# Splitting the per-tile routing stage of the first phase into separately scheduled transpose, low-part, logits and copy-out steps

A Trainium2 kernel in raw Bass, reviewed for correctness before it was run.

## The reference

~~~python
import numpy as np
import jax
import jax.numpy as jnp
def _softmax(x, axis=-1):
    return jax.nn.softmax(x, axis=axis)
def _gelu(x):
    return jax.nn.gelu(x, approximate=True)
def _silu(x):
    return jax.nn.silu(x)
def _sigmoid(x):
    return jax.nn.sigmoid(x)
def _layernorm(x, axis=-1, eps=1e-05):
    m = jnp.mean(x, axis=axis, keepdims=True)
    v = jnp.var(x, axis=axis, keepdims=True)
    return (x - m) / jnp.sqrt(v + eps)
def _scatter_add(tgt, idx, src, axis=0):
    return tgt.at[idx].add(src)
def _segment_sum(src, seg, n):
    return jax.ops.segment_sum(src, seg, n)
kernel_name = 'mk_xattn_ffn_d1_seqx_r8_b32f87'
def setup_inputs(seed: int=0):
    np.random.seed(seed)
    _w = jnp.asarray
    def _rec_inputs():
        import jax
        import jax.numpy as jnp
        _rk = jax.random.key(seed)
        x = 0.000341 + 1 * jax.random.normal(jax.random.fold_in(_rk, 1), (16, 128, 256), jnp.float32)
        _lenS = 128 - jax.random.randint(jax.random.fold_in(_rk, 7), (16,), 0, max(1, 128 // 4) + 1, jnp.int32)
        _lenS2 = 128 - jax.random.randint(jax.random.fold_in(_rk, 8), (16,), 0, max(1, 128 // 4) + 1, jnp.int32)
        _ctx_2048P = jax.random.normal(jax.random.fold_in(_rk, 11), (16, 16, 256), jnp.float32)
        _ctx_2048c = jax.random.dirichlet(jax.random.fold_in(_rk, 511), 0.3 * jnp.ones((16,), jnp.float32), (16, 128))
        _ctx_2048t = jnp.einsum('bsk,bkd->bsd', _ctx_2048c, _ctx_2048P)
        _ctx_2048t = _ctx_2048t * jax.lax.rsqrt(jnp.mean(jnp.square(_ctx_2048t)) + 1e-12) * 0.953939
        ctx_2048 = -1.47943e-05 + 1.00017 * (_ctx_2048t + 0.3 * jax.random.normal(jax.random.fold_in(_rk, 611), (16, 128, 256), jnp.float32))
        return (x, ctx_2048)
    x, ctx_2048 = _rec_inputs()
    def _L0_xattn_setup():
        import jax, jax.numpy as jnp
        import numpy as np
        def _wkv(time_decay, time_first, k, v):
            w = -jnp.exp(time_decay)
            u = time_first
            B, T, C = k.shape
            aa = jnp.zeros((B, C), dtype=k.dtype)
            bb = jnp.zeros((B, C), dtype=k.dtype)
            pp = jnp.full((B, C), -1e+38, dtype=k.dtype)
            def step(carry, kv_t):
                aa, bb, pp = carry
                kt, vt = kv_t
                ww = u + kt
                q = jnp.maximum(pp, ww)
                e1 = jnp.exp(pp - q)
                e2 = jnp.exp(ww - q)
                y_t = (e1 * aa + e2 * vt) / (e1 * bb + e2)
                ww2 = pp + w
                q2 = jnp.maximum(ww2, kt)
                e1b = jnp.exp(ww2 - q2)
                e2b = jnp.exp(kt - q2)
                new_carry = (e1b * aa + e2b * vt, e1b * bb + e2b, q2)
                return (new_carry, y_t)
            ks = jnp.transpose(k, (1, 0, 2))
            vs = jnp.transpose(v, (1, 0, 2))
            _, ys = jax.lax.scan(step, (aa, bb, pp), (ks, vs))
            return jnp.transpose(ys, (1, 0, 2))
        key = jax.random.key(seed)
        k1, k2, k3, k4 = jax.random.split(key, 4)
        B, T, C = (8, 128, 256)
        return {'batch_size': B, 'seq_len': T, 'embedding_dim': C, 'time_decay': jax.random.normal(k1, (C,), dtype=jnp.float32), 'time_first': jax.random.normal(k2, (C,), dtype=jnp.float32), 'k': jax.random.normal(k3, (B, T, C), dtype=jnp.float32), 'v': jax.random.normal(k4, (B, T, C), dtype=jnp.float32)}
    _L0_xattn_all = _L0_xattn_setup()
    _L0_xattn_in = {k: v for k, v in _L0_xattn_all.items() if k in ('time_decay', 'time_first')}
    del _L0_xattn_all
    def _L0_ffn_setup():
        import jax, jax.numpy as jnp
        import numpy as np
        DIM = 256
        INTER = 176
        E = 16
        TOPK = 4
        G = 4
        TOPK_G = 2
        N_SHARED = 2
        SHARED_INTER = N_SHARED * INTER
        ROUTE_SCALE = 1.0
        def _moe_forward(x, Wg, W1, W3, W2, Ws1, Ws3, Ws2):
            B, S, D = x.shape
            xt = x.reshape(-1, D)
            T = xt.shape[0]
            scores = jax.nn.softmax(xt @ Wg.T, axis=-1)
            sg = scores.reshape(T, G, E // G)
            group_scores = sg.max(axis=-1)
            gidx = jax.lax.top_k(group_scores, TOPK_G)[1]
            gmask = jax.nn.one_hot(gidx, G, dtype=jnp.float32).sum(axis=1) > 0
            masked = jnp.where(gmask[:, :, None], sg, -jnp.inf).reshape(T, E)
            topi = jax.lax.top_k(masked, TOPK)[1]
            weights = jnp.take_along_axis(scores, topi, axis=1) * ROUTE_SCALE
            combine = jnp.zeros((T, E), xt.dtype).at[jnp.arange(T)[:, None], topi].add(weights)
            h = jax.nn.silu(jnp.einsum('td,eid->eti', xt, W1)) * jnp.einsum('td,eid->eti', xt, W3)
            expert_out = jnp.einsum('eti,edi->etd', h, W2)
            y = jnp.einsum('etd,te->td', expert_out, combine)
            z = jax.nn.silu(xt @ Ws1.T) * (xt @ Ws3.T) @ Ws2.T
            return (y + z).reshape(B, S, D)
        key = jax.random.key(seed)
        ks = jax.random.split(key, 8)
        s = 0.02
        x = jax.random.normal(ks[0], (1, 256, DIM), dtype=jnp.float32)
        Wg = jax.random.normal(ks[1], (E, DIM), dtype=jnp.float32) * s
        W1 = jax.random.normal(ks[2], (E, INTER, DIM), dtype=jnp.float32) * s
        W3 = jax.random.normal(ks[3], (E, INTER, DIM), dtype=jnp.float32) * s
        W2 = jax.random.normal(ks[4], (E, DIM, INTER), dtype=jnp.float32) * s
        Ws1 = jax.random.normal(ks[5], (SHARED_INTER, DIM), dtype=jnp.float32) * s
        Ws3 = jax.random.normal(ks[6], (SHARED_INTER, DIM), dtype=jnp.float32) * s
        Ws2 = jax.random.normal(ks[7], (DIM, SHARED_INTER), dtype=jnp.float32) * s
        return {'x': x, 'Wg': Wg, 'W1': W1, 'W3': W3, 'W2': W2, 'Ws1': Ws1, 'Ws3': Ws3, 'Ws2': Ws2}
    _L0_ffn_all = _L0_ffn_setup()
    _L0_ffn_in = {k: v for k, v in _L0_ffn_all.items() if k in ('Wg', 'W1', 'W3', 'W2', 'Ws1', 'Ws3', 'Ws2')}
    del _L0_ffn_all
    return {'x': x, 'ctx_2048': ctx_2048, 'L0_xattn_time_decay': _L0_xattn_in['time_decay'], 'L0_xattn_time_first': _L0_xattn_in['time_first'], 'L0_ffn_Wg': _L0_ffn_in['Wg'], 'L0_ffn_W1': _L0_ffn_in['W1'], 'L0_ffn_W3': _L0_ffn_in['W3'], 'L0_ffn_W2': _L0_ffn_in['W2'], 'L0_ffn_Ws1': _L0_ffn_in['Ws1'], 'L0_ffn_Ws3': _L0_ffn_in['Ws3'], 'L0_ffn_Ws2': _L0_ffn_in['Ws2']}
def reference(x, ctx_2048, L0_xattn_time_decay, L0_xattn_time_first, L0_ffn_Wg, L0_ffn_W1, L0_ffn_W3, L0_ffn_W2, L0_ffn_Ws1, L0_ffn_Ws3, L0_ffn_Ws2):
    import jax
    import jax.numpy as jnp
    def _L0_xattn_ref(batch_size, seq_len, embedding_dim, time_decay, time_first, k, v):
        import jax, jax.numpy as jnp
        import numpy as np
        def _wkv(time_decay, time_first, k, v):
            w = -jnp.exp(time_decay)
            u = time_first
            B, T, C = k.shape
            aa = jnp.zeros((B, C), dtype=k.dtype)
            bb = jnp.zeros((B, C), dtype=k.dtype)
            pp = jnp.full((B, C), -1e+38, dtype=k.dtype)
            def step(carry, kv_t):
                aa, bb, pp = carry
                kt, vt = kv_t
                ww = u + kt
                q = jnp.maximum(pp, ww)
                e1 = jnp.exp(pp - q)
                e2 = jnp.exp(ww - q)
                y_t = (e1 * aa + e2 * vt) / (e1 * bb + e2)
                ww2 = pp + w
                q2 = jnp.maximum(ww2, kt)
                e1b = jnp.exp(ww2 - q2)
                e2b = jnp.exp(kt - q2)
                new_carry = (e1b * aa + e2b * vt, e1b * bb + e2b, q2)
                return (new_carry, y_t)
            ks = jnp.transpose(k, (1, 0, 2))
            vs = jnp.transpose(v, (1, 0, 2))
            _, ys = jax.lax.scan(step, (aa, bb, pp), (ks, vs))
            return jnp.transpose(ys, (1, 0, 2))
        assert seq_len <= 128
        return _wkv(time_decay, time_first, k, v)
    def _L0_ffn_ref(x, Wg, W1, W3, W2, Ws1, Ws3, Ws2):
        import jax, jax.numpy as jnp
        import numpy as np
        DIM = 256
        INTER = 176
        E = 16
        TOPK = 4
        G = 4
        TOPK_G = 2
        N_SHARED = 2
        SHARED_INTER = N_SHARED * INTER
        ROUTE_SCALE = 1.0
        def _moe_forward(x, Wg, W1, W3, W2, Ws1, Ws3, Ws2):
            B, S, D = x.shape
            xt = x.reshape(-1, D)
            T = xt.shape[0]
            scores = jax.nn.softmax(xt @ Wg.T, axis=-1)
            sg = scores.reshape(T, G, E // G)
            group_scores = sg.max(axis=-1)
            gidx = jax.lax.top_k(group_scores, TOPK_G)[1]
            gmask = jax.nn.one_hot(gidx, G, dtype=jnp.float32).sum(axis=1) > 0
            masked = jnp.where(gmask[:, :, None], sg, -jnp.inf).reshape(T, E)
            topi = jax.lax.top_k(masked, TOPK)[1]
            weights = jnp.take_along_axis(scores, topi, axis=1) * ROUTE_SCALE
            combine = jnp.zeros((T, E), xt.dtype).at[jnp.arange(T)[:, None], topi].add(weights)
            h = jax.nn.silu(jnp.einsum('td,eid->eti', xt, W1)) * jnp.einsum('td,eid->eti', xt, W3)
            expert_out = jnp.einsum('eti,edi->etd', h, W2)
            y = jnp.einsum('etd,te->td', expert_out, combine)
            z = jax.nn.silu(xt @ Ws1.T) * (xt @ Ws3.T) @ Ws2.T
            return (y + z).reshape(B, S, D)
        return _moe_forward(x, Wg, W1, W3, W2, Ws1, Ws3, Ws2)
    x = x + _L0_xattn_ref(16, 128, 256, L0_xattn_time_decay, L0_xattn_time_first, _layernorm(x, axis=-1), ctx_2048)
    x = x + _L0_ffn_ref(_layernorm(x, axis=-1), L0_ffn_Wg, L0_ffn_W1, L0_ffn_W3, L0_ffn_W2, L0_ffn_Ws1, L0_ffn_Ws3, L0_ffn_Ws2)
    return x
_drawn_inputs = setup_inputs
def setup_inputs(seed=0):
    import zlib
    import numpy as np
    out = dict(_drawn_inputs(seed))
    spreads = {}
    factors = {'L0_ffn_Wg': 8.0,
     'L0_ffn_W1': 8.0,
     'L0_ffn_W3': 8.0,
     'L0_ffn_W2': 8.0,
     'L0_ffn_Ws1': 3.623,
     'L0_ffn_Ws3': 3.579,
     'L0_ffn_Ws2': 3.575}
    for name, (base, spread) in spreads.items():
        noise = np.random.default_rng([zlib.crc32(name.encode()), seed]).standard_normal(out[name].shape)
        drawn = base * np.exp(spread * noise) if base else spread * noise
        out[name] = jnp.asarray(drawn.astype(out[name].dtype))
    for name, factor in factors.items():
        out[name] = (out[name] * factor).astype(out[name].dtype)
    return out
~~~

## The kernel before

This version passed the check below.

Parts that the change does not touch are left out, as marked.

~~~python
from contextlib import ExitStack
import numpy as np
import concourse.bass as bass
from concourse import mybir
ALU = mybir.AluOpType
ACT = mybir.ActivationFunctionType
AX = mybir.AxisListType
F32 = mybir.dt.float32
F32R = mybir.dt.float32r
BF16 = mybir.dt.bfloat16
F16 = mybir.dt.float16
I32 = mybir.dt.int32
U32 = mybir.dt.uint32
P = 128
NB = 16
C = 256
NT = NB * P
E = 16
NS = 2
NG, GS = 4, 4
TOP, TOP_G = 4, 2
I = 176
IH = I // 2
GB = 4
G = NB // GB
N = GB * P
BLK = NT * TOP // P + E - 1
BW = BLK + 1
LATE = 9
LAST = 3
NEG = -1e38
EPS = 1e-5
PAD = 100000.0
def ds(start, size):
    return bass.ds(start, size)
def xattn_moe_kernel(nc, x, ctx, decay, first, wg, w13, w2, out):
    xhat_dram = nc.dram_tensor("xhat_rows", [NT, C], F32, kind="Internal").ap()
    pair_dram = nc.dram_tensor("pair_rows", [TOP * NT, C], F32, kind="Internal").ap()
# ... lines 39 to 42 left out
    with ExitStack() as stack:
# ... lines 44 to 51 left out
        SL = NS + E
# ... lines 53 to 121 left out
        RING = 16
# ... lines 123 to 162 left out
        mask_bf = place("mask_bf", [P, NB * E], BF16, t4)
        assert t1[0] <= here[0] + SL * 4 * I * 4 and t2[0] <= at_lo13[0] + SL * 4 * I * 4
        assert t3[0] <= at_hi2[0] + SL * 2 * C * 4 and t4[0] <= at_lo2[0] + SL * 2 * C * 4, (t3, t4)
        pairs_in = place("pairs_in", [P, TOP, NB, C], F32, [here[0]])
        pk = [stack.enter_context(nc.psum_tensor(f"bank{i}", [P, 512], F32)) for i in range(8)]
        def sem(name):
            return stack.enter_context(nc.semaphore(name))
        def need(eng, s, count):
            if not isinstance(count, int) or count > 0:
                eng.wait_ge(s, count)
        x_loaded = [sem(f"x_loaded{i}") for i in range(3)]
        ctx_loaded = [sem(f"ctx_loaded{i}") for i in range(2)]
        small_loaded = sem("small_loaded")
        CHUNKS = [(0, 2), (2, 5), (5, SL - LATE), (SL - LATE, SL - LAST), (SL - LAST, SL)]
# ... lines 177 to 191 left out
        wkv_ready, yT_ready, x1_ready = sem("wkv_ready"), sem("yT_ready"), sem("x1_ready")
        xhat_ready = sem("xhat_ready")
        FF = {}
        for kind in ("s", "r"):
            for what in ("xT_ready", "xhi_ready", "xlo_ready", "h13_ready", "silu_ready", "h_ready", "hT_ready",
                         "hhi_ready", "hlo_ready", "y_ready"):
                FF[kind, what] = sem(f"{kind}_{what}")
        logits_ready, logits_copied, z_added, gated = sem("logits_ready"), sem("logits_copied"), sem("z_added"), sem("gated")
        wg_split = sem("wg_split")
        whi_ready, wlo_ready, wlo_last = sem("whi_ready"), sem("wlo_ready"), sem("wlo_last")
        vstep = sem("vstep")
# ... lines 203 to 210 left out
        scattered = [sem(f"scattered{i}") for i in range(2)]
        summed = sem("summed")
        block = stack.enter_context(nc.Block())
        HS = 2 * G
        UNITS = NB * NS
        def f32(ap):
            return ap.bitcast(F32)
        def by_pool(j):
            return j % 3 == 2
        def x_bank(g, b):
            return pk[7] if g < G - 1 else (pk[0], pk[2])[b % 2]
        POOL_TILES = [j for j in range(NB) if by_pool(j)]
        LATE_SPLIT = {"scores": 0, "top": 1, "mask": 2, "ranks": 3, "blocks": 4, "places": 5}
        assert len(LATE_SPLIT) == LATE - LAST
        def first_part():
            done, allowed = [0], [0]
            def units(count):
                for _ in range(count):
                    if done[0] < allowed[0]:
                        yield "ffn", done[0]
                        done[0] += 1
            def router(g, b):
                if b < GB:
                    yield from units(NS * (GB * (g - 1) + b + 1) - done[0])
                yield "router", g, b
                if b:
                    allowed[0] = NS * (GB * g + b)
            yield from [("ln1", 0), ("kt", 0), ("key", 0), ("key", 1), ("max", 0), ("clamp", 0), ("max", 1), ("kv", 0)]
            yield from [("clamp", 1), ("ln1", 1), ("kt", 1), ("kv", 1), ("split", 0)]
            for s in range(HS):
                g, odd, ahead = s // 2, s % 2, s + 2 < HS
                if ahead:
                    yield "key", s + 2
                yield "sums", s
                if s:
                    yield "x1", s - 1
                if g and not odd:
                    yield "ln2", g - 1
                if g and odd:
                    yield from router(g - 1, 1)
                if ahead:
                    yield "max", s + 2
                if s + 1 < SL - LATE:
                    yield "split", s + 1
                if g and not odd:
                    yield "xhat", g - 1
                yield from units(1)
                yield "ratio", s
                if odd and g + 2 < G:
                    yield "ln1", g + 2
                if g and odd:
                    yield from router(g - 1, 2)
                yield from units(1)
                if ahead:
                    yield "clamp", s + 2
                    yield "kv", s + 2
                yield "recip", s
                yield "wkv", s
                if g and odd:
                    yield from router(g - 1, 3)
                if odd and g + 2 < G:
                    yield "kt", g + 2
                yield from units(1)
                if g and not odd:
                    yield from router(g - 1, 0)
                yield from units(1)
                if g and odd:
                    yield from router(g - 1, 4)
            yield "x1", HS - 1
            yield "ln2", G - 1
            yield from units(2)
            yield "xhat", G - 1
            for b in range(GB + 1):
                yield from router(G - 1, b)
            allowed[0] = UNITS + 4
            for part in ("scores", "top", "mask", "ranks", "blocks", "places"):
                yield part,
                yield from units(1 + (part == "scores"))
            for k in range(TOP):
                yield "lists", k
                yield from units(1 + (k == 0))
            yield from units(UNITS)
        order = list(first_part())
        @block.sync
        def _(sp):
            def load_x(g):
                if g >= 3:
                    sp.wait_ge(x1_ready, 2 * (g - 2))
                sp.dma_start(x_in[:, g % 3], x_t[:, g * GB:(g + 1) * GB, :]).then_inc(x_loaded[g % 3], 16)
            def load_ctx(g):
                if g >= 2:
                    sp.wait_ge(kv_ready, 2 * (g - 1))
                sp.dma_start(v_in[:, g % 2], ctx[:, g]).then_inc(ctx_loaded[g % 2], 16)
            def load_weights(n):
                a, b = CHUNKS[n]
# ... lines 306 to 320 left out
            for g in range(G):
                if g == G - 1:
                    sp.wait_ge(yT_ready, HS)
                    load_weights(3)
                sp.wait_ge(xhat_ready, GB * (g + 1))
                sp.dma_start(xhat_t[:, g * GB:(g + 1) * GB, :], xhat[:]).then_inc(xhat_stored, 16)
                if g == 0:
                    load_ctx(3)
# ... lines 329 to 341 left out
        def _(pool):
# ... lines 343 to 365 left out
            pool.wait_ge(pool_const, 1)
            def power(l, g, ready, done):
                pool.wait_ge(ready, g + 1)
                n = step(pool.tensor_scalar(vpe[:], mv[l][:, :, 1], EPS, None, ALU.add))
# ... lines 370 to 374 left out
                pool.wait_ge(pstep, n)
                pool.tensor_scalar(shift[l][:], shift[l][:], -1.0, None, ALU.mult).then_inc(done, 1)
            def split_lo(slot):
                pool.wait_ge(whi_ready, 2 * (slot + 1))
                pool.tensor_tensor(w13_lo[:, slot], w13_raw[:, slot], f32(w13_hi[:, slot]), ALU.subtract).then_inc(wlo_ready, 1)
                pool.tensor_tensor(w2_lo[0:IH, slot], w2_raw[0:IH, slot], f32(w2_hi[0:IH, slot]), ALU.subtract).then_inc(wlo_ready, 1)
            for what, *a in order:
# ... lines 382 to 404 left out
                elif what == "lists":
                    k = a[0]
                    pool.wait_ge(places_ready, 1)
                    for j in range(NB):
# ... lines 409 to 413 left out
                        pool.tensor_scalar(hot_blk[:, n % RING], iota_row[:, 0:BW], blkf[:, at:at + 1], token_1[:, j:j + 1],
                                           ALU.is_equal, ALU.mult).then_inc(hot_pool_ready, 1)
            pool.wait_ge(FF["s", "h13_ready"], UNITS)
            pool.wait_ge(xhat_stored, 16 * G)
            pool.wait_ge(rows_ready, 1)
            def gather(i):
                need(pool, FF["r", "xT_ready"], i - 3)
                pool.indirect_dma_start(g_rows[:, i % 4, :], None, xhat_dram,
                                        bass.IndirectOffsetOnAxis(ap=rows_in[:, i:i + 1].bitcast(U32), axis=0)
                                        ).then_inc(gathered[i % 4], 16)
            AHEAD = 10
            for i in range(AHEAD):
                gather(i)
            for i in range(BLK):
                if i + AHEAD < BLK:
                    gather(i + AHEAD)
                pool.wait_ge(y_staged, i + 1)
                pool.indirect_dma_start(pair_dram, bass.IndirectOffsetOnAxis(ap=rows_out[:, i:i + 1].bitcast(U32), axis=0),
                                        y_rows[:, i % 2, :], None, bounds_check=TOP * NT - 1, oob_is_err=False
                                        ).then_inc(scattered[i % 2], 16)
        HT = pk[6], pk[3]
        YB = pk[7], pk[2]
        def run_blocks(eng, turn, head=None):
            LEAD, END = 7, BLK + 4
            rounds = (BLK - 2 - LEAD) // 4
            def single(i):
                if head:
                    head(None, i)
                turn(i, i % 4, lambda d: 0 <= i - d < BLK, None)
            for i in range(-2, LEAD):
                single(i)
            with eng.Fori(0, rounds) as m:
                if head:
                    head(m, 4 * m + LEAD)
                for u in range(LEAD, LEAD + 4):
                    turn(4 * m + u, u, lambda d: True, m)
            for i in range(LEAD + 4 * rounds, END):
                single(i)
        @block.scalar
        def _(act):
            act.wait_ge(small_loaded, 48)
            act.activation(wneg[:], td[:], ACT.Exp).then_inc(decay_exp, 1)
            act.activation(wg_parts[:, :, 0:E], wg_raw[:], ACT.Copy).then_inc(wg_split, 1)
            def split_hi(slot):
                n = [n for n, (a, b) in enumerate(CHUNKS) if a <= slot < b][0]
                act.wait_ge(w_loaded[n], 32)
                act.activation(w13_hi[:, slot], w13_raw[:, slot], ACT.Copy).then_inc(whi_ready, 1)
                act.activation(w2_hi[0:IH, slot], w2_raw[0:IH, slot], ACT.Copy).then_inc(whi_ready, 1)
            def x_hi_part(kind, i, bank, free):
                act.wait_ge(FF[kind, "xT_ready"], i + 1)
                need(act, FF[kind, "h13_ready"], free)
                act.activation(x_hi[:, i % 2].rearrange("p c t -> p (c t)"), bank[:, 0:2 * P], ACT.Copy
                               ).then_inc(FF[kind, "xhi_ready"], 1)
            def scale_rows(l, b, dst, src, done):
                act.activation(dst, src, ACT.Identity, bias=shift[l][:, b:b + 1], scale=rstd[l][:, b:b + 1]
                               ).then_inc(done, 1)
            for what, *a in order:
                s = a[0] if a else None
                if what == "kt":
                    act.wait_ge(rstd1_ready, s + 1)
                    need(act, kT_ready, 2 * s)
                    for b in range(GB):
                        scale_rows(0, b, k_t[:, b], x_in[:, s % 3, b], kt_ready)
                elif what == "xhat":
                    act.wait_ge(rstd2_ready, s + 1)
                    need(act, xhat_stored, 16 * s)
                    need(act, FF["s", "xT_ready"], GB * s)
                    for b in range(GB):
                        scale_rows(1, b, xhat[:, b], base[:, GB * s + b], xhat_ready)
                elif what == "key":
                    act.wait_ge(kT_ready, s + 1)
                    need(act, d_raw, s - 1)
                    act.activation(k_c[s % 2][:], pk[0][:], ACT.Copy).then_inc(k_ready, 1)
                elif what == "clamp":
                    act.wait_ge(d_ready, s + 1)
                    need(act, kv_used, s - 1)
                    for n, (over, under) in enumerate(((wdec, wneg), (uneg, tf))):
                        h_ = slice(s % 2, s % 2 + 1)
                        act.activation(clamp_pos[s % 2][:, n], wkv_d[:], ACT.Relu, bias=over[:, h_])
                        i = act.activation(clamp_neg[s % 2][:, n], wkv_d[:], ACT.Relu, bias=under[:, h_], scale=-1.0)
                    i.then_inc(clamp_ready, 1)
                    act.wait_ge(clamp_ready, s + 1)
                    act.activation(clamp_pos[s % 2][:], clamp_pos[s % 2][:], ACT.Exp, scale=-1.0).then_inc(exp_ready, 1)
                    act.activation(clamp_neg[s % 2][:], clamp_neg[s % 2][:], ACT.Exp, scale=-1.0).then_inc(exp_ready, 1)
                elif what == "split":
                    split_hi(s)
                elif what == "router":
                    g, b = a
                    if b < GB:
                        t = GB * g + b
                        act.wait_ge(FF["s", "xT_ready"], t + 1)
                        need(act, FF["s", "h13_ready"], 2 * (t - GB + 1))
                        act.activation(s_x_hi[:, b].rearrange("p c t -> p (c t)"), x_bank(g, b)[:, 0:2 * P], ACT.Copy
                                       ).then_inc(FF["s", "xhi_ready"], 1)
                elif what == "ffn":
                    n = s
                    if n < UNITS:
                        act.wait_ge(FF["s", "h13_ready"], n + 1)
                        need(act, FF["s", "hT_ready"], n - 3)
                        act.activation(h[:, n % 4], pk[4 + n % 2][:, 0:I], ACT.Tanh, scale=0.5).then_inc(FF["s", "silu_ready"], 1)
                    w = n - 2
                    if 0 <= w < UNITS:
                        act.wait_ge(FF["s", "hT_ready"], w + 1)
                        need(act, FF["s", "y_ready"], w - 1)
                        act.activation(h_hi[0:IH, w % 2].rearrange("p c t -> p (c t)"), HT[w % 2][0:IH, 0:2 * P],
                                       ACT.Copy).then_inc(FF["s", "hhi_ready"], 1)
                elif what == "scores":
                    act.wait_ge(shifted, 1)
                    act.activation(score[:], masked[:], ACT.Exp).then_inc(scores_exp, 1)
                    act.wait_ge(xhat_stored, 16 * G)
                    act.wait_ge(FF["s", "xT_ready"], NB)
                if what in LATE_SPLIT:
                    split_hi(SL - LATE + LATE_SPLIT[what])
            act.wait_ge(rows_ready, 1)
            for slot in range(SL - LAST, SL):
                split_hi(slot)
            act.activation(logits[:, 0, 0:1], token_1[:, 0:1], ACT.Silu)
            act.wait_ge(FF["s", "y_ready"], UNITS)
            def x_part(i, u):
                act.wait_ge(FF["r", "xT_ready"], i + 1)
                need(act, FF["r", "h13_ready"], i - 1)
                act.activation(x_hi[:, u % 2].rearrange("p c t -> p (c t)"), pk[u % 2][:, 0:2 * P], ACT.Copy
                               ).then_inc(FF["r", "xhi_ready"], 1)
            def turn(i, u, has, m):
                if has(0):
                    act.wait_ge(FF["r", "h13_ready"], i + 1)
                    need(act, FF["r", "hT_ready"], i - 3)
                    act.activation(h[:, u % 4], pk[4 + u % 2][:, 0:I], ACT.Silu).then_inc(FF["r", "silu_ready"], 1)
                if has(-2):
                    x_part(i + 2, u + 2)
                if has(2):
                    act.wait_ge(FF["r", "hT_ready"], i - 1)
                    need(act, FF["r", "y_ready"], i - 3)
                    act.activation(h_hi[0:IH, u % 2].rearrange("p c t -> p (c t)"), HT[u % 2][0:IH, 0:2 * P],
                                   ACT.Copy).then_inc(FF["r", "hhi_ready"], 1)
                if has(4):
                    act.wait_ge(FF["r", "y_ready"], i - 3)
                    need(act, scattered[u % 2], 16 * (i // 2 - 2 if m is None else 2 * m + u // 2 - 2))
                    act.activation(y_rows[:, u % 2], YB[u % 2][:, 0:C], ACT.Copy).then_inc(y_staged, 1)
            run_blocks(act, turn)
        @block.tensor
        def _(pe):
            pe.wait_ge(consts_ready, 7)
            def x_turn(kind, i, bank, rows):
                for c in range(2):
                    t = pe.transpose(bank[:, c * P:(c + 1) * P], rows[:, c * P:(c + 1) * P], ident[:])
                t.then_inc(FF[kind, "xT_ready"], 1)
            def products(out_, left_hi, left_lo, right_hi, right_lo):
                for c in range(2):
                    for n, (a, b) in enumerate(((left_hi, right_hi), (left_hi, right_lo), (left_lo, right_hi))):
                        m = pe.matmul(out_, a(c), b(c), start=(c == 0 and n == 0), stop=(c == 1 and n == 2))
                return m
            def h_turn(kind, b, bank):
                for c in range(2):
                    t = pe.transpose(bank[0:IH, c * P:(c + 1) * P], h[:, b, c * IH:(c + 1) * IH], ident[:])
                t.then_inc(FF[kind, "hT_ready"], 1)
            for what, *a in order:
                s = a[0] if a else None
                if what == "key":
                    pe.wait_ge(kt_ready, GB * (s // 2 + 1))
                    need(pe, k_ready, s)
                    for b in range(GB):
                        t = pe.transpose(pk[0][:, b * P:(b + 1) * P], k_t[:, b, (s % 2) * P:(s % 2 + 1) * P], ident[:])
                    t.then_inc(kT_ready, 1)
                elif what == "wkv":
                    pe.wait_ge(wkv_ready, s + 1)
                    need(pe, x1_ready, s)
                    for b in range(GB):
                        t = pe.transpose(pk[2][:, b * P:(b + 1) * P], num[s % 2][:, b * P:(b + 1) * P], ident[:])
                    t.then_inc(yT_ready, 1)
                elif what == "router":
                    g, b = a
                    if g == G - 1 and b < GB:
                        t = GB * g + b
                        pe.wait_ge(xhat_ready, t + 1)
                        need(pe, FF["s", "xlo_ready"], t - 1)
                        x_turn("s", t, x_bank(g, b), xhat[:, b])
                    if b == 1:
                        need(pe, logits_copied, GB * g)
                    if b:
                        t = GB * g + b - 1
                        pe.wait_ge(FF["s", "xlo_ready"], t + 1)
                        pe.wait_ge(wg_split, 2)
                        for c in range(2):
                            for m, l in enumerate((s_x_hi, s_x_lo)):
                                m_ = pe.matmul(pk[7][:, 2 * P + (b - 1) * 2 * E:2 * P + b * 2 * E], l[:, b - 1, c],
                                               wg_parts[:, c], start=(c == 0 and m == 0), stop=(c == 1 and m == 1))
                        m_.then_inc(logits_ready, 1)
                    if b < GB and g < G - 1:
                        t = GB * g + b
                        pe.wait_ge(xhat_ready, t + 1)
                        if b == 0:
                            need(pe, logits_copied, GB * g)
                        x_turn("s", t, pk[7], xhat[:, b])
                elif what == "ffn":
                    n = s
                    if n < UNITS:
                        if n == 0:
                            pe.wait_ge(wlo_ready, 4)
                        need(pe, FF["s", "h_ready"], n - 1)
                        b = n // 2 % GB
                        products(pk[4 + n % 2][:, 0:2 * I], lambda c: s_x_hi[:, b, c], lambda c: s_x_lo[:, b, c],
                                 lambda c: w13_hi[:, n % 2, c], lambda c: w13_lo[:, n % 2, c]
                                 ).then_inc(FF["s", "h13_ready"], 1)
                    w = n - 4
                    if w >= 0:
                        pe.wait_ge(FF["s", "hlo_ready"], w + 1)
                        if w % 2 == 0:
                            need(pe, z_added, w // 2)
                        k = 0
                        for c in range(2):
                            for l, r in ((h_hi, w2_hi), (h_hi, w2_lo), (h_lo, w2_hi)):
                                m = pe.matmul(pk[1][:, 0:C], l[0:IH, w % 2, c], r[0:IH, w % 2, c],
                                              start=(w % 2 == 0 and k == 0), stop=(w % 2 == 1 and k == 5))
                                k += 1
                        m.then_inc(FF["s", "y_ready"], 1)
# ... lines 630 to 634 left out
                elif what == "ranks":
                    pe.wait_ge(mask_ready, 1)
                    pe.matmul(pk[0][:, 0:NB * E], before[:], mask_bf[:], start=True, stop=True)
                    pe.matmul(pk[2][:, 0:NB * E], ones[:], mask_bf[:], start=True, stop=True).then_inc(ranks_ready, 1)
                elif what == "lists":
                    for j in range(NB):
# ... lines 641 to 643 left out
                        if by_pool(j):
                            pe.wait_ge(hot_pool_ready, from_pool)
                        pe.matmul(pk[7][:, s * BW:(s + 1) * BW], hot_q[:, n % RING], hot_blk[:, n % RING],
                                  start=(j == 0), stop=(j == NB - 1)).then_inc(hot_used, 1)
            pe.wait_ge(z_added, NB)
            pe.wait_ge(rows_ready, 1)
            slots = {}
            def head(m, i):
                count = 4 if m is not None else 1
                for stage, at in (("first", i), ("second", i - 4)):
                    if m is None and not 0 <= at < BLK:
                        continue
                    ap = block_slot[0:1, at:at + 1] if m is None else block_slot[0:1, ds(at, count)]
                    _, got = nc.values_load_multi_w_load_instructions(
                        ap, engines=(mybir.EngineType.PE,), min_val=NS, max_val=SL - 1,
                        skip_runtime_bounds_check_because="clamped when computed")
                    slots[stage] = got
            def turn(i, u, has, m):
                n = 0 if m is None else u - 7
                if has(-2):
                    pe.wait_ge(gathered[(u + 2) % 4], 16 * ((i + 2) // 4 + 1 if m is None else m + (u + 2) // 4 + 1))
                    need(pe, FF["r", "xlo_ready"], i + 1)
                    x_turn("r", i, pk[u % 2], g_rows[:, (u + 2) % 4])
                if m is None and i == 0:
                    pe.wait_ge(wlo_ready, 2 * (SL - LAST))
                    pe.wait_ge(wlo_last, 2 * LAST)
                if has(0):
                    slot = slots["first"][n]
                    pe.wait_ge(FF["r", "xlo_ready"], i + 1)
                    need(pe, FF["r", "h_ready"], i - 1)
                    products(pk[4 + u % 2][:, 0:2 * I], lambda c: x_hi[:, u % 2, c], lambda c: x_lo[:, u % 2, c],
                             lambda c: w13_hi[:, ds(slot, 1), c], lambda c: w13_lo[:, ds(slot, 1), c]
                             ).then_inc(FF["r", "h13_ready"], 1)
                if has(4):
                    slot = slots["second"][n]
# ... lines 679 to 689 left out
        def _(dve):
# ... lines 691 to 704 left out
            step(dve.tensor_scalar(uneg[:], tf[:], -1.0, None, ALU.mult))
            dve.wait_ge(wg_split, 1)
            dve.tensor_tensor(wg_parts[:, :, E:2 * E], wg_raw[:], f32(wg_parts[:, :, 0:E]), ALU.subtract).then_inc(wg_split, 1)
            after(m)
            for hh in range(2):
# ... lines 710 to 721 left out
            counts = [0]
            def x_lo_part(kind, i, lo, hi, bank):
                dve.wait_ge(FF[kind, "xhi_ready"], i + 1)
                dve.tensor_tensor(lo.rearrange("p c t -> p (c t)"), bank[:, 0:2 * P],
                                  f32(hi).rearrange("p c t -> p (c t)"), ALU.subtract
                                  ).then_inc(FF[kind, "xlo_ready"], 1)
            def h_lo_part(kind, i, u, bank):
                dve.wait_ge(FF[kind, "hhi_ready"], i + 1)
# ... lines 730 to 747 left out
            def add_z(t):
                dve.wait_ge(FF["s", "y_ready"], 2 * t + 2)
                dve.scalar_tensor_tensor(base[:, t], pk[1][:, 0:C], 0.5, base[:, t], ALU.mult, ALU.add).then_inc(z_added, 1)
            def recurrence(what, s):
                g = s // 2
# ... lines 753 to 796 left out
            def scores():
                dve.wait_ge(logits_copied, NB)
                n = step(dve.tensor_reduce(tmax[:], logits[:], AX.X, ALU.max))
                after(n)
                dve.tensor_tensor(masked[:], logits[:], bc(tmax[:].unsqueeze(2), [P, NB, E]), ALU.subtract).then_inc(shifted, 1)
                dve.wait_ge(scores_exp, 1)
                n = step(dve.tensor_reduce(tsum[:], score[:], AX.X, ALU.add))
# ... lines 804 to 859 left out
            def blocks():
# ... lines 861 to 879 left out
                after(m)
                m = step(dve.tensor_scalar(slotf[:], slotf[:], float(E - 1), float(NS), ALU.min, ALU.add))
                after(m)
                m = step(dve.tensor_copy(block_slot[:], slotf[:]))
            def places():
                m = step(dve.tensor_tensor(cmp_gt[:], cmp_gt[:], total[:], ALU.subtract))
                after(m)
                m = step(dve.tensor_tensor(pos[:], pk[0][:, 0:NB * E].rearrange("p (j e) -> p j e", e=E),
                                           cmp_gt[:].rearrange("p e j -> p j e"), ALU.add))
                after(m)
# ... lines 890 to 906 left out
            def lists(k):
                for j in range(NB):
# ... lines 909 to 911 left out
                    dve.tensor_scalar(hot_q[:, n % RING], iota_row[:], placef[:, at:at + 1], None, ALU.is_equal
                                      ).then_inc(hot_ready, 1)
                    if not by_pool(j):
                        dve.tensor_scalar(hot_blk[:, n % RING], iota_row[:, 0:BW], blkf[:, at:at + 1], token_1[:, j:j + 1],
                                          ALU.is_equal, ALU.mult).then_inc(hot_ready, 1)
            def rows():
                dve.wait_ge(hot_used, NB * TOP)
                n = step(dve.tensor_copy(listed[:].rearrange("p k b -> p (k b)"), pk[7][:, 0:TOP * BW]))
                after(n)
                step(dve.tensor_scalar(filled[:], listed[:], 0.5, None, ALU.is_gt))
                n = step(dve.tensor_reduce(tok[:], listed[:].rearrange("p k b -> p b k"), AX.X, ALU.add))
                after(n)
                a1 = step(dve.scalar_tensor_tensor(kth[:], filled[:, 2], 2.0, filled[:, 1], ALU.mult, ALU.add))
                step(dve.tensor_scalar(empty[:], tok[:], 0.5, PAD, ALU.is_lt, ALU.mult))
                a2 = step(dve.tensor_scalar(rows_f[:], tok[:], -1.0, 0.0, ALU.add, ALU.max))
                after(a2)
                a2 = step(dve.tensor_copy(rows_in[:], rows_f[:]))
                after(a1)
                a1 = step(dve.scalar_tensor_tensor(kth[:], filled[:, 3], 3.0, kth[:], ALU.mult, ALU.add))
                after(a1)
                a1 = step(dve.scalar_tensor_tensor(kth[:], kth[:], float(NT), tok[:], ALU.mult, ALU.add))
                after(a1)
                a1 = step(dve.scalar_tensor_tensor(kth[:], kth[:], -1.0, empty[:], ALU.add, ALU.add))
                after(a1)
                a1 = step(dve.tensor_copy(rows_out[:], kth[:]))
                after(a1)
                dve.sem_inc(rows_ready, 1)
            for what, *a in order:
                if what in ("ln1", "ln2"):
                    norms(what, a[0])
                elif what == "router":
                    g, b = a
                    if b < GB:
                        x_lo_part("s", GB * g + b, s_x_lo[:, b], s_x_hi[:, b], x_bank(g, b))
                    else:
                        dve.wait_ge(logits_ready, GB * (g + 1))
                        parts = pk[7][:, 2 * P:2 * P + GB * 2 * E].rearrange("p (b h e) -> p b h e", h=2, e=E)
                        n = step(dve.tensor_copy(logits[:, GB * g:GB * (g + 1)], parts[:, :, 0]))
                        after(n)
                        dve.tensor_tensor(logits[:, GB * g:GB * (g + 1)], logits[:, GB * g:GB * (g + 1)], parts[:, :, 1],
                                          ALU.add).then_inc(logits_copied, GB)
                elif what == "ffn":
                    ffn(a[0])
                elif what == "lists":
                    lists(a[0])
                    if a[0] == TOP - 1:
                        rows()
                elif what == "scores":
                    scores()
                elif what == "top":
                    top_()
                elif what == "mask":
                    mask()
                elif what == "ranks":
                    ranks()
                elif what == "blocks":
                    blocks()
                elif what == "places":
                    places()
                elif what not in ("kt", "key", "clamp", "kv", "xhat", "split"):
                    recurrence(what, a[0])
            add_z(NB - 1)
            for slot in range(SL - LAST, SL):
                dve.wait_ge(whi_ready, 2 * (slot + 1))
                dve.tensor_tensor(w13_lo[:, slot], w13_raw[:, slot], f32(w13_hi[:, slot]), ALU.subtract).then_inc(wlo_last, 1)
                dve.tensor_tensor(w2_lo[0:IH, slot], w2_raw[0:IH, slot], f32(w2_hi[0:IH, slot]), ALU.subtract).then_inc(wlo_last, 1)
            def turn(i, u, has, m):
                if has(-1):
                    x_lo_part("r", i + 1, x_lo[:, (u + 1) % 2], x_hi[:, (u + 1) % 2], pk[(u + 1) % 2])
                if has(1):
                    dve.wait_ge(FF["r", "silu_ready"], i)
                    dve.tensor_tensor(h[:, (u - 1) % 4], h[:, (u - 1) % 4], pk[4 + (u - 1) % 2][:, I:2 * I], ALU.mult
                                      ).then_inc(FF["r", "h_ready"], 1)
                if has(3):
                    h_lo_part("r", i - 3, u - 3, HT[(u - 3) % 2])
            run_blocks(dve, turn)
            dve.wait_ge(z_added, NB)
            last = {}
            for n_ in range(NB // 2):
                dve.wait_ge(pairs_loaded[n_], 16 * TOP)
                for k in range(TOP):
                    for j in (2 * n_, 2 * n_ + 1):
# ... lines 994 to 997 left out
                        if k == TOP - 1:
                            i.then_inc(summed, 1)
                        else:
                            last[j] = step(i)
_INS = ["x", "ctx", "decay", "first", "wg", "w13", "w2"]
def kernel(x, ctx_2048, L0_xattn_time_decay, L0_xattn_time_first, L0_ffn_Wg, L0_ffn_W1, L0_ffn_W3, L0_ffn_W2,
           L0_ffn_Ws1, L0_ffn_Ws3, L0_ffn_Ws2):
    import concourse.bacc as _bacc
    from concourse.bass_utils import run_bass_kernel_spmd as _run
    a = {k: np.asarray(t) for k, t in dict(x=x, ctx=ctx_2048, decay=L0_xattn_time_decay, first=L0_xattn_time_first,
                                           wg=L0_ffn_Wg, w1=L0_ffn_W1, w3=L0_ffn_W3, w2=L0_ffn_W2, s1=L0_ffn_Ws1,
                                           s3=L0_ffn_Ws3, s2=L0_ffn_Ws2).items()}
    w1 = np.concatenate([a["s1"].reshape(NS, I, C), a["w1"]])
    w3 = np.concatenate([a["s3"].reshape(NS, I, C), a["w3"]])
    w2 = np.concatenate([a["s2"].reshape(C, NS, I).transpose(1, 0, 2), a["w2"]])
    w13 = np.concatenate([w1, w3], axis=1)
    arrays = {
# ... lines 1015 to 1017 left out
        "wg": a["wg"].reshape(E, 2, P).transpose(2, 1, 0),
        "w13": w13.reshape(NS + E, 2 * I, 2, P).transpose(3, 0, 2, 1),
        "w2": w2.reshape(NS + E, C, 2, IH).transpose(3, 0, 2, 1),
    }
    nc = _bacc.Bacc("TRN2", target_bir_lowering=False, num_devices=1)
    data, args = {}, []
    for name in _INS:
        t = np.ascontiguousarray(arrays[name])
        data[f"in_{name}_dram"] = t
        args.append(nc.dram_tensor(f"in_{name}_dram", t.shape, mybir.dt.from_np(t.dtype), kind="ExternalInput").ap())
    o = nc.dram_tensor("out_0_dram", (NB, P, C), F32, kind="ExternalOutput").ap()
# ... lines 1029 to 1032 left out
~~~

## The change

The old "router" item tied the transpose of one token tile, its split into high and low parts, and the logits of the previous tile to one point in the shared schedule. The change breaks it into "turn" (PE transposes, ACT copies the high part), "low" (DVE forms the low part), "logits" (PE) and "gather" (DVE copies four tiles' logits out of PSUM). Each step can then be placed where its engine would otherwise idle in the WKV recurrence. The last group runs two transposes ahead over two banks, and "kt" moves in front of "wkv".

~~~diff
--- before.py
+++ after.py
@@ -228,14 +228,15 @@
                 for _ in range(count):
                     if done[0] < allowed[0]:
                         yield "ffn", done[0]
                         done[0] += 1
-            def router(g, b):
-                if b < GB:
-                    yield from units(NS * (GB * (g - 1) + b + 1) - done[0])
-                yield "router", g, b
-                if b:
-                    allowed[0] = NS * (GB * g + b)
+            def turn(g, b):
+                yield from units(NS * (GB * (g - 1) + b + 1) - done[0])
+                yield "turn", g, b
+            def low(g, b):
+                yield "low", g, b
+                yield "logits", g, b
+                allowed[0] = NS * (GB * g + b + 1)
             yield from [("ln1", 0), ("kt", 0), ("key", 0), ("key", 1), ("max", 0), ("clamp", 0), ("max", 1), ("kv", 0)]
             yield from [("clamp", 1), ("ln1", 1), ("kt", 1), ("kv", 1), ("split", 0)]
             for s in range(HS):
                 g, odd, ahead = s // 2, s % 2, s + 2 < HS
@@ -243,46 +244,56 @@
                     yield "key", s + 2
                 yield "sums", s
                 if s:
                     yield "x1", s - 1
+                if g and odd:
+                    yield from low(g - 1, 1)
+                    yield from turn(g - 1, 2)
                 if g and not odd:
                     yield "ln2", g - 1
-                if g and odd:
-                    yield from router(g - 1, 1)
                 if ahead:
                     yield "max", s + 2
                 if s + 1 < SL - LATE:
                     yield "split", s + 1
                 if g and not odd:
                     yield "xhat", g - 1
                 yield from units(1)
                 yield "ratio", s
+                if g and odd:
+                    yield from low(g - 1, 2)
+                    yield from turn(g - 1, 3)
                 if odd and g + 2 < G:
                     yield "ln1", g + 2
-                if g and odd:
-                    yield from router(g - 1, 2)
                 yield from units(1)
                 if ahead:
                     yield "clamp", s + 2
                     yield "kv", s + 2
+                if g and not odd:
+                    yield from turn(g - 1, 0)
                 yield "recip", s
+                if odd and g + 2 < G:
+                    yield "kt", g + 2
                 yield "wkv", s
                 if g and odd:
-                    yield from router(g - 1, 3)
-                if odd and g + 2 < G:
-                    yield "kt", g + 2
+                    yield from low(g - 1, 3)
                 yield from units(1)
                 if g and not odd:
-                    yield from router(g - 1, 0)
+                    yield from low(g - 1, 0)
+                    yield from turn(g - 1, 1)
+                if g and odd:
+                    yield "gather", g - 1
                 yield from units(1)
-                if g and odd:
-                    yield from router(g - 1, 4)
             yield "x1", HS - 1
             yield "ln2", G - 1
             yield from units(2)
             yield "xhat", G - 1
-            for b in range(GB + 1):
-                yield from router(G - 1, b)
+            for b in range(2):
+                yield from turn(G - 1, b)
+            for b in range(GB):
+                yield from low(G - 1, b)
+                if b + 2 < GB:
+                    yield from turn(G - 1, b + 2)
+            yield "gather", G - 1
             allowed[0] = UNITS + 4
             for part in ("scores", "top", "mask", "ranks", "blocks", "places"):
                 yield part,
                 yield from units(1 + (part == "scores"))
@@ -496,16 +507,15 @@
                     act.activation(clamp_pos[s % 2][:], clamp_pos[s % 2][:], ACT.Exp, scale=-1.0).then_inc(exp_ready, 1)
                     act.activation(clamp_neg[s % 2][:], clamp_neg[s % 2][:], ACT.Exp, scale=-1.0).then_inc(exp_ready, 1)
                 elif what == "split":
                     split_hi(s)
-                elif what == "router":
+                elif what == "turn":
                     g, b = a
-                    if b < GB:
-                        t = GB * g + b
-                        act.wait_ge(FF["s", "xT_ready"], t + 1)
-                        need(act, FF["s", "h13_ready"], 2 * (t - GB + 1))
-                        act.activation(s_x_hi[:, b].rearrange("p c t -> p (c t)"), x_bank(g, b)[:, 0:2 * P], ACT.Copy
-                                       ).then_inc(FF["s", "xhi_ready"], 1)
+                    t = GB * g + b
+                    act.wait_ge(FF["s", "xT_ready"], t + 1)
+                    need(act, FF["s", "h13_ready"], 2 * (t - GB + 1))
+                    act.activation(s_x_hi[:, b].rearrange("p c t -> p (c t)"), x_bank(g, b)[:, 0:2 * P], ACT.Copy
+                                   ).then_inc(FF["s", "xhi_ready"], 1)
                 elif what == "ffn":
                     n = s
                     if n < UNITS:
                         act.wait_ge(FF["s", "h13_ready"], n + 1)
@@ -580,32 +590,25 @@
                     need(pe, x1_ready, s)
                     for b in range(GB):
                         t = pe.transpose(pk[2][:, b * P:(b + 1) * P], num[s % 2][:, b * P:(b + 1) * P], ident[:])
                     t.then_inc(yT_ready, 1)
-                elif what == "router":
+                elif what == "turn":
                     g, b = a
-                    if g == G - 1 and b < GB:
-                        t = GB * g + b
-                        pe.wait_ge(xhat_ready, t + 1)
-                        need(pe, FF["s", "xlo_ready"], t - 1)
-                        x_turn("s", t, x_bank(g, b), xhat[:, b])
-                    if b == 1:
-                        need(pe, logits_copied, GB * g)
-                    if b:
-                        t = GB * g + b - 1
-                        pe.wait_ge(FF["s", "xlo_ready"], t + 1)
-                        pe.wait_ge(wg_split, 2)
-                        for c in range(2):
-                            for m, l in enumerate((s_x_hi, s_x_lo)):
-                                m_ = pe.matmul(pk[7][:, 2 * P + (b - 1) * 2 * E:2 * P + b * 2 * E], l[:, b - 1, c],
-                                               wg_parts[:, c], start=(c == 0 and m == 0), stop=(c == 1 and m == 1))
-                        m_.then_inc(logits_ready, 1)
-                    if b < GB and g < G - 1:
-                        t = GB * g + b
-                        pe.wait_ge(xhat_ready, t + 1)
-                        if b == 0:
-                            need(pe, logits_copied, GB * g)
-                        x_turn("s", t, pk[7], xhat[:, b])
+                    t = GB * g + b
+                    pe.wait_ge(xhat_ready, t + 1)
+                    need(pe, FF["s", "xlo_ready"], t if g < G - 1 else t - 1)
+                    need(pe, logits_copied, GB * min(g, G - 2))
+                    x_turn("s", t, x_bank(g, b), xhat[:, b])
+                elif what == "logits":
+                    g, b = a
+                    pe.wait_ge(FF["s", "xlo_ready"], GB * g + b + 1)
+                    pe.wait_ge(wg_split, 2)
+                    need(pe, logits_copied, GB * g)
+                    for c in range(2):
+                        for m, l in enumerate((s_x_hi, s_x_lo)):
+                            m_ = pe.matmul(pk[7][:, 2 * P + b * 2 * E:2 * P + (b + 1) * 2 * E], l[:, b, c],
+                                           wg_parts[:, c], start=(c == 0 and m == 0), stop=(c == 1 and m == 1))
+                    m_.then_inc(logits_ready, 1)
                 elif what == "ffn":
                     n = s
                     if n < UNITS:
                         if n == 0:
@@ -938,19 +941,19 @@
                 dve.sem_inc(rows_ready, 1)
             for what, *a in order:
                 if what in ("ln1", "ln2"):
                     norms(what, a[0])
-                elif what == "router":
+                elif what == "low":
                     g, b = a
-                    if b < GB:
-                        x_lo_part("s", GB * g + b, s_x_lo[:, b], s_x_hi[:, b], x_bank(g, b))
-                    else:
-                        dve.wait_ge(logits_ready, GB * (g + 1))
-                        parts = pk[7][:, 2 * P:2 * P + GB * 2 * E].rearrange("p (b h e) -> p b h e", h=2, e=E)
-                        n = step(dve.tensor_copy(logits[:, GB * g:GB * (g + 1)], parts[:, :, 0]))
-                        after(n)
-                        dve.tensor_tensor(logits[:, GB * g:GB * (g + 1)], logits[:, GB * g:GB * (g + 1)], parts[:, :, 1],
-                                          ALU.add).then_inc(logits_copied, GB)
+                    x_lo_part("s", GB * g + b, s_x_lo[:, b], s_x_hi[:, b], x_bank(g, b))
+                elif what == "gather":
+                    g = a[0]
+                    dve.wait_ge(logits_ready, GB * (g + 1))
+                    parts = pk[7][:, 2 * P:2 * P + GB * 2 * E].rearrange("p (b h e) -> p b h e", h=2, e=E)
+                    n = step(dve.tensor_copy(logits[:, GB * g:GB * (g + 1)], parts[:, :, 0]))
+                    after(n)
+                    dve.tensor_tensor(logits[:, GB * g:GB * (g + 1)], logits[:, GB * g:GB * (g + 1)], parts[:, :, 1],
+                                      ALU.add).then_inc(logits_copied, GB)
                 elif what == "ffn":
                     ffn(a[0])
                 elif what == "lists":
                     lists(a[0])
@@ -967,9 +970,9 @@
                 elif what == "blocks":
                     blocks()
                 elif what == "places":
                     places()
-                elif what not in ("kt", "key", "clamp", "kv", "xhat", "split"):
+                elif what not in ("kt", "key", "clamp", "kv", "xhat", "split", "turn", "logits"):
                     recurrence(what, a[0])
             add_z(NB - 1)
             for slot in range(SL - LAST, SL):
                 dve.wait_ge(whi_ready, 2 * (slot + 1))
~~~

## The check

The check is the build for the chip, then a run in the instruction-level simulator with its race detector on. The run must end, and the outputs must be finite and agree with the reference within bounds. The ways it can end:

A. it passes
B. a data race: two accesses to the same memory (SBUF, PSUM or DRAM) that nothing orders, a PSUM bank conflict among them
C. a semaphore race: a wait that different increments can meet, or an increment or clear that is not ordered with a wait and can change what the wait sees
D. deadlock or hang: instructions wait on each other for ever, whether the build finds the cycle, the simulator stops, or the run times out
E. NaN or inf turns up in an output or on the way
F. wrong values: finite, but they differ from the reference by more than the check allows
G. a read of memory that was never written or still holds another tile's data, or an access out of bounds
H. the build refuses the kernel: no space, an operand or instruction that the hardware rules do not allow, or a check of the builder such as low-precision accumulation
I. the chip stops the program with an error

## The review, before the run

Every engine walks the same `order` list. The schedule can therefore deadlock if some item waits on a later item, or if the waits inside one item form a cycle.

**Order and waits**
- PE "turn" waits `xhat_ready` t+1, and "xhat" g precedes turn(g,0) everywhere.
- For g<3 PE "turn" needs `xlo_ready` ≥ t. The list gives low 0, turn 1, low 1, turn 2, low 2, turn 3, low 3, so the producer is always earlier.
- For g=3 it needs t−1. Turns 12 and 13 need 11 and 12, both met by group 2. Turns 14 and 15 need 13 and 14, supplied by low(3,0) and low(3,1), which precede them.
- `need(pe, logits_copied, GB * min(g, G - 2))` asks for 0, 4, 8, 8. Gathers 0 and 1 sit at s=3 and s=5, while turns (1,0) and (2,0) sit at s=4 and s=6.
- PE "logits" in group 3 needs 12, and gather 2 is at s=7, before it.
- ACT "turn" needs `h13_ready` 2(t−3). The `units(...)` call inside `turn` forces those ffn items out first. `allowed` is at least 2(t−1) there, so the call is not cut short. Negative counts yield nothing.
- `allowed` rises only after "logits" of the tile, so PE "ffn" still inherits the `xlo_ready` wait for `s_x_hi` and `s_x_lo`. The tail still reaches UNITS+4.

**PSUM bank pk[7], groups 0–2**
- PE transposes into columns 0:256; ACT reads after `xT_ready`; DVE reads after `xhi_ready`. PE logits wait `xlo_ready` t+1, and the next transpose waits for the same count.
- ACT and DVE therefore never read the bank together, and PE never writes under a reader.
- DVE "gather" reads after `logits_ready` 4(g+1). The next PE write to that bank, turn(g+1,0) or logits(3,0), waits for `logits_copied` 4(g+1).
- Each logits group is four adjacent matmuls with its own `start`. Later transposes or starts may clear written-bits but not finished data, as the Trainium skill's PSUM page states.

**PSUM banks pk[0] and pk[2], group 3**
- This is the place that deserves the least trust, because transposes now run two ahead.
- Turn 14 reuses pk[0] after `xlo_ready` 13, so tile 12 has been read by both ACT and DVE. Turn 15 reuses pk[2] after 14.
- First use is behind `xhat_ready` ≥ 13, which follows the last x1 and ln2. Earlier key copies from pk[0] and x1 reads of pk[2] are over.
- The `min` weakens the `logits_copied` wait only for these turns, which do not touch pk[7].
- "ranks" writes pk[0] and pk[2] behind `mask_ready`, after every low.

**SBUF reuse**
- `s_x_hi[:, b]` is overwritten after both FFN units of tile t−4. PE ran that tile's logits before them. `s_x_lo` follows transitively through `xhi_ready`.
- `xhat` is rewritten only after `xT_ready` 4g and `xhat_stored` 16g; both producers are earlier.
- "kt" moved ahead of "wkv" still needs `kT_ready` 2(g+2). Keys 3 and 5 are issued at the top of s=1 and s=3, so the counts 4 and 6 are met.
- Late weights load after `yT_ready` 8. Nothing moved from before wkv 7 to after it, so the overlays are no more exposed than before.

**Semaphores and values**
- `xT_ready`, `xhi_ready`, `xlo_ready`, `logits_ready` and `logits_copied` each keep one producing engine and the same totals (16 each).
- `b * 2 * E` with `l[:, b, c]` is the old `b - 1` form renumbered, and gather reads the same 128 columns.
- DVE excludes "turn" and "logits" from its `recurrence` fallback; "low" and "gather" have their own branches. The relative order of sums, x1, max, ratio, recip and wkv is unchanged.

**Remaining doubt**
- Pool's schedule branches are not shown. A leftover "router" branch or a catch-all there would matter, but nothing in the routing steps needs Pool.

Chances: A 91%, B 3%, C 1%, D 2%, E 0.5%, F 1%, G 0.5%, H 0.5%, I 0.5%.

Forecast: A

## The result

The version passed the check.

## Which parts matter

Each of these was run through the same check:

- the change without its part at lines 584 to 607 (from `elif what == "router":`) of the kernel before: read memory that it had not written, or went out of bounds ("RuntimeError: Attempt to read data for sbuf tensor s_x_hi_56 (id: 13) accessed memory that's uninitialized")
- the change without its part at lines 942 to 971 (from `elif what == "router":`) of the kernel before: deadlocked ("DeadlockException: Deadlock detected! / simulate(): machine quiescent with 7 timeline(s) still parked — deadlock: /   core 0 I-1208: parked on SemWait { wait: SyncWait { sync_type: semaphore, id: 143, ant_name: Some("s_xT_ready"), wait_mode: sem_ge_imm, wait_value: Some(2), wait_reg: None }, receive_overhead_ns: 8 }")

## Why

PE, ACT, DVE and Pool walk the same `order` list, and each issues its own share of each item; the printed sync code loops over groups instead. What decides is whether each item's waits are met by items earlier in the list, and whether each buffer's last reader is waited for.

**FFN operands.** PE's "ffn" branch has no `xlo_ready` wait of its own for `s_x_hi` and `s_x_lo`; as printed, the step that reads them waits on `wlo_ready` for n = 0 and on `h_ready`. The order comes from PE having passed "logits" of that tile, with `pe.wait_ge(FF["s", "xlo_ready"], GB * g + b + 1)`. The schedule keeps the units behind it by raising the limit after that item: `allowed[0] = NS * (GB * g + b + 1)`. The run without the new PE branches shows the dependence. "turn" and "logits" then match nothing on PE, and the run stopped on an uninitialised read of `s_x_hi_56`. That fits PE reaching its first "ffn" unguarded. Raising `allowed` in `turn` would open the same hole for a unit placed before "low" and "logits" (not run).

**The chain through DVE.** In the list, low(0,0) and logits(0,0) come before turn(0,1). In the run without the new DVE part, "turn", "low", "logits" and "gather" all fall to `recurrence`, whose body is mostly left out, and no printed code raises `FF["s", "xlo_ready"]`. PE would hold at logits(0,0) waiting for count 1. ACT, further on at turn(0,1), waits for `xT_ready` 2, which PE would issue only after logits(0,0). The tool reported a waiter on `s_xT_ready` with value 2, and in the printed code only ACT's turn with t = 1 asks for that value. That PE is among the other parked timelines is inferred, since the message quoted names one wait.

**pk[7], groups 0 to 2.** PE writes the transpose, ACT reads after `xT_ready`, and DVE reads after `xhi_ready`. `need(pe, FF["s", "xlo_ready"], t if g < G - 1 else t - 1)` holds the next transpose until DVE has read the previous tile. PE's own list gives the same order: logits of the previous tile comes before this turn and already waits for count t, so t − 1 here would still be covered while the list keeps that order (not run). DVE's "gather" read is protected by the `logits_copied` wait: gather 0 is at s = 3 and turn(1,0) at s = 4, gather 1 at s = 5 and turn(2,0) at s = 6.

**pk[0] and pk[2], group 3.** Tiles alternate banks, so t − 1 suffices. Tile 14 waits for count 13, which means tile 12 has been read by ACT and then DVE. These turns ask `logits_copied` for only 8 because they leave pk[7] alone. The writes to pk[7] are in "logits", which has its own `need(pe, logits_copied, GB * g)`, 12 for this group. Gather 2, at s = 7, supplies it.

**Split-buffer reuse.** ACT overwrites slot b of `s_x_hi` after `need(act, FF["s", "h13_ready"], 2 * (t - GB + 1))`, that is 2(t − 3), both units of tile t − 4. `units(NS * (GB * (g - 1) + b + 1) - done[0])` puts those units in the list first. At turn(3,3), t = 15, 24 are needed and `allowed` is 28 after low(3,1). DVE's write to `s_x_lo` follows ACT through `xhi_ready`.

**"kt" before "wkv".** It needs `kT_ready` 4 in s = 1 and 6 in s = 3. Keys 3 and 5 were issued at the top of those steps.

**Not settled.** The two partial runs show that the new PE and DVE parts are needed; they do not remove single waits. The schedule and the ACT branch were not run apart. Pool's schedule branches are largely left out, so for them the full pass is the only evidence. Whether the new placement saves time is not shown.

## On a chip

The pass leaves open the chip's real timing on the shared banks: the Trainium skill's PSUM page says that accesses by two engines to one bank and quadrant at the same time raise an error and can return wrong data, so the semaphore waits in the code must hold there too. By that same page, a later `start` matmul in pk[7] clears written-bits but not the data it does not write, so finished logits in other columns stay. Nothing shown covers a run on a chip.

## The review in hindsight

The forecast of A was right. The deciding step was to compare every changed wait with its producer's place in the shared list, with counts: the `xlo_ready` threshold t or t − 1, `logits_copied` 0, 4, 8, 8 for turns and 12 for the last logits, and `h13_ready` 2(t − 3) against `units(...)`.

The line "PE "ffn" still inherits the `xlo_ready` wait" named a dependence that the partial run without the PE branches later bore out, with its read of unwritten `s_x_hi`. The order low, turn, low in the second bullet agrees with the deadlock seen when the DVE branches were left out. The review rightly gave the Pool branches as the open doubt, as most of them are left out of the listing. Its opening sentence is too wide, since the printed sync code does not walk `order`; no flaw shows in the steps that carried the result.

## What to carry to other kernels

When one schedule item is split into several, look for consumers that had no wait of their own and relied on the old item's place in program order. Here PE's "ffn" takes its guard from "logits", and without the PE branches the run read unwritten memory. Then, for each engine's copy of the list, check that the producer of every wait value comes earlier, and that each new item name has a branch on every engine that must act on it and falls into no catch-all elsewhere; here the run without the DVE part ended in a deadlock.
